# A change to a kernel

A Trainium2 kernel in Tile for eight cores. Each change is traced through the code before it is run; then its result is given, and at the end why.

## The inputs

From the reference program:

~~~python
kernel_name = 'mk_seq_postln_d1_jaxref_r8_c81600'
~~~

The reference program's inputs, by name, type and shape, before any split over the cores:

~~~text
L0_attn_x: bfloat16 [32, 256, 128]
L0_attn_Wq: bfloat16 [512, 128]
L0_attn_Wk: bfloat16 [512, 128]
L0_attn_Wv: bfloat16 [1024, 128]
L0_ffn_w1_w: bfloat16 [512, 128]
L0_ffn_w1_s: bfloat16 [512]
L0_ffn_w2_w: bfloat16 [512, 128]
L0_ffn_w2_s: bfloat16 [512]
L0_ffn_h1_w: bfloat16 [512, 512]
L0_ffn_h1_s: bfloat16 [512]
L0_ffn_h2_w: bfloat16 [512, 512]
L0_ffn_h2_s: bfloat16 [512]
L0_ffn_w3_w: bfloat16 [128, 512]
L0_ffn_w3_s: bfloat16 [128]
~~~

## The kernel

This version passes the check below.

~~~python
from concourse import bass, mybir
from concourse.libnrt import (
    PhysicalAddress,
    get_dma_mask_from_physical,
    logical_to_physical_core_id,
)
from concourse.masks import make_identity
AF = mybir.ActivationFunctionType
ALU = mybir.AluOpType
BF = mybir.dt.bfloat16
F32 = mybir.dt.float32
ET = mybir.EngineType
B, H, EPS = 4, 8, 1e-5
GROUPS = ((0, 1, 2), (3, 4, 5), (6, 7))
BANK = 2048
WARM = 18
ORDER = """
QK_0_0_0/v/0 QK_0_0_3/v/1 QK_0_0_1/s/2 QK_0_1_3/v/3 V_0_0_0/s/4 QK_0_1_1/v/5 V_1_1_1/s/0 V_0_1_0/s/6 V_0_1_1/s/1
V_1_0_1/v/2 QK_0_0_2/s/3 QK_0_1_0/v/4 V_2_0_1/v/5 S_1_3/-/6,0 QK_1_1_3/s/1 QK_1_0_3/v/2 S_0_1/-/4,3 FH_0_1/-/
QK_0_1_2/v/7 QK_1_1_2/s/6 PV_1_2_0/-/5 QK_1_1_1/v/2 QK_1_0_0/v/1 S_0_0/-/0,7 V_1_1_0/v/4 V_2_1_1/s/3 S_1_1/-/5,6
V_0_0_1/s/2 V_2_1_0/v/0 PV_0_0_1/-/1 V_1_0_0/v/7 QK_1_0_1/v/3 S_0_3/-/4,5 PV_0_0_0/-/0 QK_1_1_0/s/6 QK_1_0_2/s/2
S_0_2/-/1,7 PV_0_2_0/-/4 FH_0_3/-/ S_1_0/-/5,3 PV_0_2_1/-/6 V_2_0_0/s/0 S_1_2/-/2,4 PV_1_2_1/-/1 PV_0_1_0/-/7
FH_1_3/-/ PV_0_1_1/-/6 PV_1_0_0/-/5 PV_1_0_1/-/3 HS_0_0/-/0 S_2_3/-/2,7 PV_1_1_0/-/6 HS_0_1/-/ HS_0_2/-/ LNA_0/-/
PV_1_1_1/-/5 PV_2_2_0/-/3 S_2_2/-/7,2 S_2_1/-/6,4 HS_1_0/-/1 HS_1_1/-/ LNB_0/-/ HS_1_2/-/ LNA_1/-/ PV_2_2_1/-/2
S_2_0/-/3,7 PV_2_1_0/-/0 LNB_1/-/ X1T_0/s/4 V_3_0_0/s/6 FH_1_0/-/ S_3_0/-/5,2 PV_2_1_1/-/3 FH_1_1/-/ PV_2_0_1/-/7
PV_2_0_0/-/4 X1T_1/s/1 L0_0_1/-/6,5 V_3_1_1/s/3 FH_0_0/-/ V_3_1_0/s/2 L0_1_1/-/1,7 L0_0_0/-/0,4 HS_2_0/-/3 V_3_0_1/s/6
S_3_1/-/2,5 HS_2_1/-/ S_3_2/-/1,6 HS_2_2/-/ FH_0_2/-/ PV_3_0_0/-/2 PV_3_0_1/-/7 L0_1_0/-/0,1 S_3_3/-/4,5 PV_3_1_1/-/6
FH_1_2/-/ LNA_2/-/ PV_3_1_0/-/2 HS_3_0/-/7 PV_3_2_1/-/0 PV_3_2_0/-/5 H1_0_2/-/4 H1_0_3/-/6 LNB_2/-/ H1_0_0/-/1
HS_3_1/-/ FLAG/-/ HS_3_2/-/ LNA_3/-/ X1T_2/v/5 H1_0_1/-/3 FLAGPE/-/1 FLAGV/-/ LNB_3/-/ L0_2_0/-/6,5 L0_2_1/-/0,1 IF/-/
X1T_3/s/3 H2_0_1/-/4 L0_3_0/-/6,3 L0_3_1/-/5,7 H2_0_0/-/0 H2_0_2/-/1 H2_0_3/-/6 H1_1_2/-/1 H1_1_3/-/6 H1_1_0/-/7
H1_1_1/-/1
"""
def input_shard_spec():
    return {"L0_attn_x": (("core_a", "core_b", "hbm"), None, None)}
def kernel(tc, ins, outs):
    nc = tc.nc
    out = outs[0]
    x = ins["L0_attn_x"]
    with (
        tc.sbuf_pool(name="const", bufs=1) as cp,
        tc.sbuf_pool(name="work", bufs=2) as wp,
        tc.sbuf_pool(name="pt", bufs=6) as pp,
        tc.psum_pool(name="psum", bufs=1) as ps,
    ):
        uid = [0]
        def bank(b, shape, dt=F32):
            uid[0] += 1
            return ps.tile(shape, dt, name=f"ps{uid[0]}", tag=f"ps{uid[0]}", offset=b * BANK)
        xT = cp.tile([128, B, 256], BF, name="xT")
        xn = cp.tile([128, B, 2, 128], BF, name="xn")
        wqn = cp.tile([128, 4, 128], BF, name="wqn")
        wkn = cp.tile([128, 4, 128], BF, name="wkn")
        wqT = cp.tile([128, 512], BF, name="wqT")
        wkT = cp.tile([128, 512], BF, name="wkT")
        wvT = cp.tile([128, 8, 128], BF, name="wvT")
        wr = [cp.tile([128, 512], BF, name="w1r"), cp.tile([128, 512], BF, name="w2r")]
        hr = [cp.tile([128, 4, 512], BF, name="h1r"), cp.tile([128, 4, 512], BF, name="h2r")]
        w3r = cp.tile([128, 4, 128], BF, name="w3r")
        w1T = cp.tile([128, 512], BF, name="w1T")
        w2T = cp.tile([128, 512], BF, name="w2T")
        h1T = cp.tile([128, 4, 512], BF, name="h1T")
        h2T = cp.tile([128, 4, 512], BF, name="h2T")
        w3T = cp.tile([128, 4, 128], BF, name="w3T")
        srow = [cp.tile([128, n], BF, name=f"srow{i}") for i, n in enumerate((512, 512, 512, 512, 128))]
        def dmaT(o, i):
            nc.sync.dma_start(out=o, in_=i, transpose=True)
        nc.sync.dma_start(out=wqn[:], in_=ins["L0_attn_Wq"].rearrange("(p c) d -> p c d", c=4))
        nc.scalar.dma_start(out=wkn[:], in_=ins["L0_attn_Wk"].rearrange("(p c) d -> p c d", c=4))
        dmaT(xT[:, 0:2].rearrange("d b n -> d (b n)"), x[0:2].rearrange("b n d -> (b n) d"))
        dmaT(wvT[:].rearrange("i c d -> i (c d)"), ins["L0_attn_Wv"][:, :])
        dmaT(xT[:, 2:4].rearrange("d b n -> d (b n)"), x[2:4].rearrange("b n d -> (b n) d"))
        ident = cp.tile([128, 128], BF, name="ident")
        make_identity(nc, ident[:])
        kc = cp.tile([128, 4, 2], F32, name="kc")
        nc.gpsimd.memset(kc[:, :, 0:1], EPS)
        nc.gpsimd.memset(kc[:, :, 1:2], -0.5)
        ones = cp.tile([128, 1], BF, name="ones")
        nc.gpsimd.memset(ones[:], 1.0)
        V = cp.tile([128, B, 2, 8, 129], BF, name="V")
        nc.gpsimd.memset(V[:, :, :, :, 128:129].rearrange("p b m h o -> p (b m h) o"), 1.0)
        nc.sync.dma_start(out=xn[:], in_=x.rearrange("b (p j) d -> p b j d", p=128))
        for i, n in enumerate(("w1", "w2", "h1", "h2", "w3")):
            sn = ins[f"L0_ffn_{n}_s"]
            nc.sync.dma_start(out=srow[i][:], in_=sn.rearrange("(a o) -> a o", a=1).to_broadcast([128, sn.shape[0]]))
        dmaT(wr[0][:], ins["L0_ffn_w1_w"][:, :])
        dmaT(wr[1][:], ins["L0_ffn_w2_w"][:, :])
        for i, n in enumerate(("h1", "h2")):
            dmaT(hr[i][:], ins[f"L0_ffn_{n}_w"][:, :])
        dmaT(w3r[:], ins["L0_ffn_w3_w"][:, :])
        g = nc.gpsimd
        def fold_w():
            g.tensor_scalar(out=srow[0][:], in0=srow[0][:], scalar1=0.5, scalar2=None, op0=ALU.mult)
            g.tensor_tensor(out=w1T[:], in0=wr[0][:], in1=srow[0][:], op=ALU.mult)
            g.tensor_tensor(out=w2T[:], in0=wr[1][:], in1=srow[1][:], op=ALU.mult)
        def fold_h(i, ic):
            g.tensor_tensor(out=(h1T, h2T)[i][:, ic, :], in0=hr[i][:, ic, :], in1=srow[2 + i][:], op=ALU.mult)
        def fold_w3():
            g.tensor_tensor(out=w3T[:], in0=w3r[:], in1=srow[4][:].unsqueeze(1).to_broadcast([128, 4, 128]), op=ALU.mult)
        def evac(o, i, eng):
            if eng == "v":
                nc.vector.tensor_copy(out=o, in_=i)
            else:
                nc.scalar.copy(out=o, in_=i)
        QT = cp.tile([128, 4, B, 256], BF, name="QT")
        KT = cp.tile([128, 4, B, 256], BF, name="KT")
        x1 = cp.tile([128, B, 2, 128], BF, name="x1")
        x1T = cp.tile([128, B, 2, 128], BF, name="x1T")
        y = cp.tile([128, B, 2, 128], BF, name="y")
        recv = cp.tile([128, B, 7, 256], BF, name="recv")
        R = cp.tile([128, B, 2, 8, 1], F32, name="R")
        def fl(t):
            return t.rearrange("p b j d -> p (b j) d")
        def fl2(t):
            return t.rearrange("p b j d -> p (b j d)")
        def xq(half):
            return xT[:, 2 * half : 2 * half + 2, :].rearrange("d b (p j) -> d b j p", j=2)
        def xk(half):
            return xT[:, 2 * half : 2 * half + 2, :].rearrange("d b n -> d (b n)")
        def qk1(w, half, c, eng, bk):
            wT, dst = ((wqT, QT), (wkT, KT))[w]
            t = bank(bk, [128, 512])
            nc.tensor.matmul(t[:], lhsT=wT[:, 128 * c : 128 * c + 128], rhs=(xk, xq)[w == 0](half), start=True, stop=True)
            evac(dst[:, c, 2 * half : 2 * half + 2].rearrange("p b n -> p (b n)"), t[:], eng)
        def v1(b, mb, k, eng, bk):
            t = bank(bk, [128, 4, 128])
            nc.tensor.matmul(t[:].rearrange("p c d -> p (c d)"), lhsT=xT[:, b, 128 * mb : 128 * mb + 128],
                             rhs=wvT[:, 4 * k : 4 * k + 4].rearrange("p c d -> p (c d)"), start=True, stop=True)
            evac(V[:, b, mb, 4 * k : 4 * k + 4, 0:128], t[:], eng)
        def ln_stats(srcs):
            n = len(srcs)
            st = wp.tile([128, 4, 6], F32, tag="st", name="st", bufs=4)
            mv = wp.tile([128, 4, 2], F32, tag="mv", name="mv", bufs=4)
            rs = wp.tile([128, 4, 1], F32, tag="rs", name="rs", bufs=4)
            for j in range(n):
                nc.vector.bn_stats(out=st[:, j, :], in_=srcs[j])
            for j in range(n):
                nc.vector.bn_aggr(out=mv[:, j, :], in_=st[:, j, :])
            nc.gpsimd.tensor_tensor(out=rs[:, 0:n], in0=mv[:, 0:n, 1:2], in1=kc[:, 0:n, 0:1], op=ALU.add)
            nc.gpsimd.tensor_tensor(out=rs[:, 0:n], in0=rs[:, 0:n], in1=kc[:, 0:n, 1:2], op=ALU.pow)
            return mv, rs
        def ln_apply(srcs, dsts, mv, rs):
            for j in range(len(srcs)):
                nc.vector.tensor_scalar(out=dsts[j], in0=srcs[j], scalar1=mv[:, j, 0:1], scalar2=rs[:, j],
                                        op0=ALU.subtract, op1=ALU.mult)
        pts, zs, accs, lns = {}, {}, {}, {}
        def scores(b, c, banks):
            ts = [bank(k, [128, 2, 256]) for k in banks]
            for mb in range(2):
                for hh in range(2):
                    sl = slice(64 * hh, 64 * hh + 64)
                    nc.tensor.matmul(ts[hh][:, mb, :], lhsT=KT[sl, c, b, 128 * mb : 128 * mb + 128],
                                     rhs=QT[sl, c, b, :], start=True, stop=True)
            pt = pp.tile([128, 2, 2, 256], BF, tag="pt", name="pt")
            for hh in range(2):
                nc.scalar.activation(out=pt[:, hh], in_=ts[hh][:], func=AF.Exp)
            pts[b, c] = pt
        def pv(b, gi, nb, bk):
            g = GROUPS[gi]
            n = len(g)
            if b not in zs:
                zs[b] = wp.tile([128, 2, 8, 128], BF, tag="z", name="z", bufs=3)
            t = bank(bk, [128, 3, 129])
            for s, h in enumerate(g):
                for mb in range(2):
                    nc.tensor.matmul(t[:, s, :], lhsT=pts[b, h // 2][:, h % 2, mb, 128 * nb : 128 * nb + 128],
                                     rhs=V[:, b, mb, h, :], start=(mb == 0), stop=(mb == 1))
            r = R[:, b, nb, g[0] : g[0] + n]
            nc.vector.reciprocal(out=r, in_=t[:, 0:n, 128:129])
            nc.vector.tensor_tensor(out=zs[b][:, nb, g[0] : g[0] + n, :], in0=t[:, 0:n, 0:128],
                                    in1=r.to_broadcast([128, n, 128]), op=ALU.mult)
        def headsum(b, gi, bk=None):
            if gi == 0:
                accs[b] = bank(bk, [128, 2, 128])
                nc.tensor.matmul(accs[b][:], lhsT=ident[:], rhs=xn[:, b], start=True, stop=False)
            for h in GROUPS[gi]:
                nc.tensor.matmul(accs[b][:], lhsT=ident[:], rhs=zs[b][:, :, h, :], start=False, stop=(h == H - 1))
        def acc(b):
            return [accs[b][:, j, :] for j in range(2)]
        def ln1_a(b):
            lns[b] = ln_stats(acc(b))
        def ln1_b(b):
            ln_apply(acc(b), [x1[:, b, j, :] for j in range(2)], *lns[b])
        g0 = [wp.tile([128, 4, 512], BF, tag="g0", name=f"g0{i}") for i in range(2)]
        g1 = [wp.tile([128, 4, 512], BF, tag="g1", name=f"g1{i}") for i in range(2)]
        g2 = [wp.tile([128, 4, 512], BF, tag="g2", name=f"g2{i}") for i in range(2)]
        def x1t(b, eng, bk):
            t = bank(bk, [128, 2, 128], BF)
            for j in range(2):
                nc.tensor.transpose(t[:, j, :], x1[:, b, j, :], ident[:])
            evac(x1T[:, b], t[:], eng)
        def l0(b, c, banks):
            rhs = x1T[:, b].rearrange("p j d -> p (j d)")
            ta = bank(banks[0], [128, 2, 256])
            tb = bank(banks[1], [128, 2, 256])
            for t, w in ((ta, w1T), (tb, w2T)):
                for k in range(2):
                    o = 128 * (2 * c + k)
                    nc.tensor.matmul(t[:, k, :], lhsT=w[:, o : o + 128], rhs=rhs, start=True, stop=True)
            th = wp.tile([128, 2, 256], F32, tag="th", name="th", bufs=3)
            nc.scalar.activation(out=th[:], in_=ta[:], func=AF.Tanh)
            sl = wp.tile([128, 2, 256], F32, tag="sl", name="sl", bufs=3)
            nc.vector.scalar_tensor_tensor(out=sl[:], in0=th[:], scalar=1.0, in1=ta[:], op0=ALU.add, op1=ALU.mult)
            cols = slice(256 * (b % 2), 256 * (b % 2) + 256)
            nc.vector.tensor_tensor(out=g0[b // 2][:, 2 * c : 2 * c + 2, cols], in0=sl[:], in1=tb[:], op=ALU.mult)
        def lh(half, src, dst, wT, oc, bk):
            t = bank(bk, [128, 512])
            for ic in range(4):
                nc.tensor.matmul(t[:], lhsT=wT[:, ic, 128 * oc : 128 * oc + 128], rhs=src[half][:, ic, :],
                                 start=(ic == 0), stop=(ic == 3))
            nc.scalar.activation(out=dst[half][:, oc, :], in_=t[:], func=AF.Gelu)
        def h2_cols(lo, hi, banks):
            for o, bk in zip((0, 2), banks):
                t = bank(bk, [128, 2, hi - lo])
                for k in range(2):
                    for ic in range(4):
                        nc.tensor.matmul(t[:, k, :], lhsT=h2T[:, ic, 128 * (o + k) : 128 * (o + k) + 128],
                                         rhs=g1[1][:, ic, lo:hi], start=(ic == 0), stop=(ic == 3))
                nc.scalar.activation(out=g2[1][:, o : o + 2, lo:hi], in_=t[:], func=AF.Gelu)
        def l3(blocks, bk):
            t = bank(bk, [128, len(blocks), 128])
            for i, (b, j) in enumerate(blocks):
                tb = 2 * (b % 2) + j
                nc.tensor.matmul(t[:, i, :], lhsT=ident[:], rhs=x1[:, b, j, :], start=True, stop=False)
                for ic in range(4):
                    nc.tensor.matmul(t[:, i, :], lhsT=g2[b // 2][:, ic, 128 * tb : 128 * tb + 128],
                                     rhs=w3T[:, ic, :], start=False, stop=(ic == 3))
            srcs = [t[:, i, :] for i in range(len(blocks))]
            return srcs, blocks, ln_stats(srcs)
        def ln2_b(st):
            srcs, blocks, mr = st
            ln_apply(srcs, [y[:, b, j, :] for b, j in blocks], *mr)
        def store(b):
            nc.sync.dma_start(out=out[b].rearrange("(p j) d -> p (j d)", p=128),
                              in_=y[:, b].rearrange("p j d -> p (j d)"))
        fi = cp.tile([1, 1], mybir.dt.int32, name="fi")
        f3 = cp.tile([128, 1], BF, name="f3")
        fps = []
        def flag_rows():
            Rf = R[:].rearrange("p a b c o -> p (a b c o)")
            f1 = wp.tile([128, 64], F32, tag="f1", name="f1")
            f2 = wp.tile([128, 64], F32, tag="f2", name="f2")
            nc.vector.tensor_scalar(out=f1[:], in0=Rf, scalar1=1e-24, scalar2=None, op0=ALU.is_ge)
            nc.vector.scalar_tensor_tensor(out=f2[:], in0=Rf, scalar=1e24, in1=f1[:], op0=ALU.is_le, op1=ALU.mult)
            nc.vector.tensor_reduce(out=f3[:], in_=f2[:], axis=mybir.AxisListType.X, op=ALU.min)
        def flag_count(bk):
            fps.append(bank(bk, [1, 1]))
            nc.tensor.matmul(fps[0][:], lhsT=f3[:], rhs=ones[:], start=True, stop=True)
        def flag_value():
            nc.vector.tensor_scalar(out=fi[:], in0=fps[0][:], scalar1=127.5, scalar2=None, op0=ALU.is_lt)
        def exact_attention(b, c, z):
            qs = wp.tile([128, 256], BF, tag="qs", name="qs")
            ks = wp.tile([128, 256], BF, tag="ks", name="ks")
            nc.vector.tensor_copy(out=qs[:], in_=QT[:, bass.ds(c, 1), bass.ds(b, 1), :].rearrange("p c b n -> p (c b n)"))
            nc.vector.tensor_copy(out=ks[:], in_=KT[:, bass.ds(c, 1), bass.ds(b, 1), :].rearrange("p c b n -> p (c b n)"))
            for hh in range(2):
                sl, h = slice(64 * hh, 64 * hh + 64), bass.ds(2 * c + hh, 1)
                for nb in range(2):
                    t = bank(0, [128, 256])
                    nc.tensor.matmul(t[:], lhsT=qs[sl, 128 * nb : 128 * nb + 128], rhs=ks[sl, :], start=True, stop=True)
                    nm = wp.tile([128, 1], F32, tag="nm", name="nm")
                    nc.vector.tensor_reduce(out=nm[:], in_=t[:], axis=mybir.AxisListType.X, op=ALU.max)
                    nc.vector.tensor_scalar(out=nm[:], in0=nm[:], scalar1=-1.0, scalar2=None, op0=ALU.mult)
                    pn = wp.tile([128, 256], BF, tag="pn", name="pn")
                    nc.scalar.activation(out=pn[:], in_=t[:], func=AF.Exp, bias=nm[:, 0:1])
                    tt = bank(1, [128, 2, 128], BF)
                    for mb in range(2):
                        nc.tensor.transpose(tt[:, mb, :], pn[:, 128 * mb : 128 * mb + 128], ident[:])
                    pm = wp.tile([128, 2, 128], BF, tag="pm", name="pm")
                    nc.vector.tensor_copy(out=pm[:], in_=tt[:])
                    o = bank(2, [128, 129])
                    for mb in range(2):
                        nc.tensor.matmul(o[:], lhsT=pm[:, mb, :], rhs=V[:, bass.ds(b, 1), mb, h, :].rearrange("p b h d -> p (b h d)"),
                                         start=(mb == 0), stop=(mb == 1))
                    r = wp.tile([128, 1], F32, tag="rr", name="rr")
                    nc.vector.reciprocal(out=r[:], in_=o[:, 128:129])
                    nc.vector.tensor_scalar(out=z[:, nb, h, :].rearrange("p h d -> p (h d)"), in0=o[:, 0:128], scalar1=r[:, 0:1], scalar2=None, op0=ALU.mult)
        def exact_x1():
            with tc.For_i(0, B, 1) as b:
                z = wp.tile([128, 2, 8, 128], BF, tag="z", name="z", bufs=3)
                with tc.For_i(0, 4, 1) as c:
                    exact_attention(b, c, z)
                a = bank(3, [128, 2, 128])
                nc.tensor.matmul(a[:], lhsT=ident[:], rhs=xn[:, bass.ds(b, 1)].rearrange("p b j d -> p (b j) d"), start=True, stop=False)
                for h in range(H):
                    nc.tensor.matmul(a[:], lhsT=ident[:], rhs=z[:, :, h, :], start=False, stop=(h == H - 1))
                srcs = [a[:, j, :] for j in range(2)]
                ln_apply(srcs, [x1[:, bass.ds(b, 1), j, :].rearrange("p b d -> p (b d)") for j in range(2)], *ln_stats(srcs))
        outv = out.rearrange("(r b) (p j) d -> b p r (j d)", b=B, p=128)
        chunks = (((0, 0, 2), (1, 0, 2)), ((2, 0, 2),), ((3, 0, 1), (3, 1, 2)))
        def gather(cc, k, part=None):
            pieces = chunks[k] if part is None else chunks[k][part : part + 1]
            last = part is None or part == len(chunks[k]) - 1
            for arm in tc.SwitchCoreId([ET.Pool, ET.SP]):
                me = arm.logical % 8
                base = arm.logical - me
                p0 = logical_to_physical_core_id(base, arm.node_id_4, trn_type="TRN2")
                if me == 0:
                    if not last:
                        continue
                    if k == 0:
                        cc.wait_entry_barrier(synchronizes=[recv[:]])
                    tot = 0
                    for r in range(1, 8):
                        src = logical_to_physical_core_id(base + r, arm.node_id_4, trn_type="TRN2")
                        tot += len(chunks[k]) * bin(get_dma_mask_from_physical(src, p0)).count("1")
                    bsl = sorted({p[0] for p in chunks[k]})
                    cc.wait_inc(cc.sems[k], tot, acquire=[recv[:, b] for b in bsl])
                    for b in bsl:
                        nc.sync.dma_start(out=outv[b][:, 1:8, :], in_=recv[:, b])
                else:
                    pa0 = PhysicalAddress.from_phys(p0, node_id=arm.node_id_4)
                    m = get_dma_mask_from_physical(arm.pa.phys, p0)
                    for b, j0, j1 in pieces:
                        cc.remote_dma(recv[:, b, me - 1, 128 * j0 : 128 * j1], y[:, b, j0:j1].rearrange("p j d -> p (j d)"),
                                      remote_sem=cc.sems[k], pid=pa0.pnc, routing_id=pa0.rid, dma_engine_mask=m)
        with tc.manual_schedule(engines={ET.PE, ET.Activation, ET.DVE, ET.Pool}):
            warm = bank(7, [128, 128])
            for _ in range(WARM):
                nc.tensor.matmul(warm[:], lhsT=ident[:], rhs=ident[:], start=True, stop=True)
            fold_w()
            def wtrans(src, dst, bk):
                t = bank(bk, [128, 8, 128], BF)
                for c in range(4):
                    nc.tensor.transpose(t[:, c, :], src[:, c, :], ident[:])
                d = dst[:].rearrange("d (p c) -> d c p", c=4)
                evac(d[:, 0:2], t[:, 0:2], "s")
                evac(d[:, 2:4], t[:, 2:4], "v")
            wtrans(wqn, wqT, 6)
            wtrans(wkn, wkT, 7)
            def exact_path():
                exact_x1()
                for b in range(3):
                    x1t(b, "v", 4)
                    for c in range(2):
                        l0(b, c, (5, 6))
                for oc in range(4):
                    lh(0, g0, g1, h1T, oc, oc)
            pieces = {
                "QK": lambda a, e, k: qk1(a[1], a[0], a[2], e, k[0]),
                "V": lambda a, e, k: v1(a[0], a[1], a[2], e, k[0]),
                "S": lambda a, e, k: scores(a[0], a[1], k),
                "PV": lambda a, e, k: pv(a[0], a[1], a[2], k[0]),
                "HS": lambda a, e, k: headsum(a[0], a[1], *k),
                "LNA": lambda a, e, k: ln1_a(a[0]),
                "LNB": lambda a, e, k: ln1_b(a[0]),
                "FH": lambda a, e, k: fold_h(a[0], a[1]),
                "X1T": lambda a, e, k: x1t(a[0], e, k[0]),
                "L0": lambda a, e, k: l0(a[0], a[1], k),
                "H1": lambda a, e, k: lh(a[0], g0, g1, h1T, a[1], k[0]),
                "H2": lambda a, e, k: lh(a[0], g1, g2, h2T, a[1], k[0]),
                "FLAG": lambda a, e, k: flag_rows(),
                "FLAGPE": lambda a, e, k: flag_count(k[0]),
                "FLAGV": lambda a, e, k: flag_value(),
            }
            order = [item.split("/") for item in ORDER.split()]
            order = [(n.split("_")[0], [int(v) for v in n.split("_")[1:]], e, [int(v) for v in k.split(",") if v]) for n, e, k in order]
            cut = [n for n, *_ in order].index("IF")
            for n, a, e, k in order[:cut]:
                pieces[n](a, e, k)
            flag = nc.values_load(fi[0:1, 0:1], min_val=0, max_val=1)
            with tc.collective(replica_groups=[list(range(8))], shared_outs=[recv[:]], sems=len(chunks)) as cc:
                with tc.If(flag > 0, preferred_fallthrough_block=False):
                    exact_path()
                for n, a, e, k in order[cut + 1 :]:
                    pieces[n](a, e, k)
                fold_w3()
                last = [k[0] for n, a, e, k in order[-4:]]
                free = [k for k in range(8) if k not in last] + last
                s01 = l3([(0, 0), (0, 1), (1, 0), (1, 1)], free[0])
                h2_cols(0, 256, free[1:3])
                ln2_b(s01)
                store(0)
                store(1)
                gather(cc, 0)
                h2_cols(256, 384, free[3:5])
                s2 = l3([(2, 0), (2, 1)], free[5])
                h2_cols(384, 512, free[6:8])
                s30 = l3([(3, 0)], free[1])
                ln2_b(s2)
                store(2)
                gather(cc, 1)
                ln2_b(s30)
                gather(cc, 2, 0)
                s31 = l3([(3, 1)], free[2])
                ln2_b(s31)
                store(3)
                gather(cc, 2, 1)
~~~

## The check

Each version is built for the chip and then run in the instruction-level simulator with its race detector on. The run must end, and the outputs must be finite and agree with the reference within bounds. A version can fail by a data race, a semaphore race, a deadlock, NaN or inf, wrong values, a read of memory that it has not written, or a refusal by the build. The simulator fills memory that was never written with NaN and refuses most reads of bytes that still belong to an earlier tile. Tile gives a tile its slot at its first write; tiles of one tag take their slots in the order in which the code first writes them, while other ready work may be reordered; a deadlock over slots is found when the kernel is built.

## Change 1, to the kernel above

~~~diff
--- before.py
+++ after.py
@@ -15,21 +15,22 @@
 BANK = 2048
 WARM = 18
 ORDER = """
-QK_0_0_0/v/0 QK_0_0_3/v/1 QK_0_0_1/s/2 QK_0_1_3/v/3 V_0_0_0/s/4 QK_0_1_1/v/5 V_1_1_1/s/0 V_0_1_0/s/6 V_0_1_1/s/1
-V_1_0_1/v/2 QK_0_0_2/s/3 QK_0_1_0/v/4 V_2_0_1/v/5 S_1_3/-/6,0 QK_1_1_3/s/1 QK_1_0_3/v/2 S_0_1/-/4,3 FH_0_1/-/
-QK_0_1_2/v/7 QK_1_1_2/s/6 PV_1_2_0/-/5 QK_1_1_1/v/2 QK_1_0_0/v/1 S_0_0/-/0,7 V_1_1_0/v/4 V_2_1_1/s/3 S_1_1/-/5,6
-V_0_0_1/s/2 V_2_1_0/v/0 PV_0_0_1/-/1 V_1_0_0/v/7 QK_1_0_1/v/3 S_0_3/-/4,5 PV_0_0_0/-/0 QK_1_1_0/s/6 QK_1_0_2/s/2
-S_0_2/-/1,7 PV_0_2_0/-/4 FH_0_3/-/ S_1_0/-/5,3 PV_0_2_1/-/6 V_2_0_0/s/0 S_1_2/-/2,4 PV_1_2_1/-/1 PV_0_1_0/-/7
-FH_1_3/-/ PV_0_1_1/-/6 PV_1_0_0/-/5 PV_1_0_1/-/3 HS_0_0/-/0 S_2_3/-/2,7 PV_1_1_0/-/6 HS_0_1/-/ HS_0_2/-/ LNA_0/-/
-PV_1_1_1/-/5 PV_2_2_0/-/3 S_2_2/-/7,2 S_2_1/-/6,4 HS_1_0/-/1 HS_1_1/-/ LNB_0/-/ HS_1_2/-/ LNA_1/-/ PV_2_2_1/-/2
-S_2_0/-/3,7 PV_2_1_0/-/0 LNB_1/-/ X1T_0/s/4 V_3_0_0/s/6 FH_1_0/-/ S_3_0/-/5,2 PV_2_1_1/-/3 FH_1_1/-/ PV_2_0_1/-/7
-PV_2_0_0/-/4 X1T_1/s/1 L0_0_1/-/6,5 V_3_1_1/s/3 FH_0_0/-/ V_3_1_0/s/2 L0_1_1/-/1,7 L0_0_0/-/0,4 HS_2_0/-/3 V_3_0_1/s/6
-S_3_1/-/2,5 HS_2_1/-/ S_3_2/-/1,6 HS_2_2/-/ FH_0_2/-/ PV_3_0_0/-/2 PV_3_0_1/-/7 L0_1_0/-/0,1 S_3_3/-/4,5 PV_3_1_1/-/6
-FH_1_2/-/ LNA_2/-/ PV_3_1_0/-/2 HS_3_0/-/7 PV_3_2_1/-/0 PV_3_2_0/-/5 H1_0_2/-/4 H1_0_3/-/6 LNB_2/-/ H1_0_0/-/1
-HS_3_1/-/ FLAG/-/ HS_3_2/-/ LNA_3/-/ X1T_2/v/5 H1_0_1/-/3 FLAGPE/-/1 FLAGV/-/ LNB_3/-/ L0_2_0/-/6,5 L0_2_1/-/0,1 IF/-/
-X1T_3/s/3 H2_0_1/-/4 L0_3_0/-/6,3 L0_3_1/-/5,7 H2_0_0/-/0 H2_0_2/-/1 H2_0_3/-/6 H1_1_2/-/1 H1_1_3/-/6 H1_1_0/-/7
-H1_1_1/-/1
+QK_0_0_0/v/0 QK_0_0_3/v/1 QK_0_1_0/s/2 QK_0_1_3/s/3 QK_0_0_1/v/4 FH_0_2/-/ V_0_1_1/v/5 S_1_0/-/6 S_0_0/-/0 V_3_0_1/v/2
+QK_0_1_1/v/4 QK_0_0_2/s/3 V_0_1_0/s/5 QK_0_1_2/v/2 V_0_0_0/v/6 QK_1_0_1/v/7 V_1_1_1/s/4 S_0_1/-/0 S_0_2/-/2
+QK_1_1_1/v/5 V_0_0_1/s/6 QK_1_1_2/v/4 V_1_1_0/v/7 PP_0_0/-/0 S_0_3/-/4 S_1_2/-/2 PP_0_1/-/6 V_1_0_1/s/0 PP_0_2/-/4
+PS_0_0/-/ PS_0_1/-/ PS_0_2/-/ V_2_0_1/s/1 S_1_3/-/2 S_1_1/-/6 V_1_0_0/v/0 V_2_0_0/v/1 QK_1_0_2/v/4 V_3_1_0/s/5
+PP_1_2/-/2 PS_0_3/-/ QK_1_1_0/s/0 QK_1_0_0/v/1 S_3_1/-/6 FH_0_1/-/ PP_1_1/-/4 S_2_2/-/2 S_2_1/-/6 V_2_1_0/s/0 LNA_0/-/
+PS_1_1/-/ V_3_1_1/v/1 PP_1_0/-/4 PS_1_0/-/ LNB_0/-/ V_2_1_1/s/2 S_2_0/-/6 S_3_0/-/0 PS_1_2/-/ QK_1_0_3/v/3 PP_2_1/-/4
+X1T_0/s/2 PS_1_3/-/ PP_2_0/-/6 L0_0_1/-/3,2 V_3_0_0/s/0 QK_1_1_3/s/1 FH_0_0/-/ S_3_2/-/4 LNA_1/-/ FH_0_3/-/ PS_2_0/-/
+PP_3_0/-/6 S_3_3/-/0 PP_3_1/-/2 LNB_1/-/ L0_0_0/-/4,5 S_2_3/-/0 FH_1_3/-/ PP_3_2/-/6 HS_3_0/-/2 X1T_1/s/3 PP_2_2/-/0
+HS_2_0/-/4 L0_1_1/-/3,5 FH_1_2/-/ HS_3_1/-/ L0_1_0/-/6,7 PS_2_1/-/ HS_3_2/-/ H1_0_1/-/0 FH_1_0/-/ FH_1_1/-/ LNA_3/-/
+FLAG/-/ H1_0_0/-/3 HS_2_1/-/ LNA_2/-/ LNB_3/-/ H1_1_0/-/5 FLAGPE/-/3 FLAGV/-/ LNB_2/-/ H1_1_1/-/1 X1T_3/v/5 IF/-/
+H2_0_0/-/6 X1T_2/v/7 L0_3_1/-/0,1 H2_0_1/-/2 L0_2_0/-/3,4 L0_2_1/-/5,0 L0_3_0/-/7,2 H2_1_1/-/1 FW3/-/ L3_0/-/3
+H2_1_0/-/6 H1_2_1/-/4 L3_1/-/5 LNC_0/-/ H1_2_0/-/2 H1_3_1/-/4 H2_2_1/-/1 H1_3_0/-/2 LNC_1/-/ H2_2_0/-/4 LND_0/-/
+H2J_0_1/-/0 H2J_0_0/-/1 L3_2/-/7 H2J_1_1/-/4 H2J_1_0/-/6 L3J_0/-/3 L3J_1/-/4 LND_1/-/ GA_0/-/ LNC_2/-/ LNCJ_0/-/
+LNCJ_1/-/ LND_2/-/ GA_1/-/ LNDJ_0/-/ GA_2/-/ LNDJ_1/-/ GA_3/-/
 """
+HEADSUM = (4, 4, 1, 0)
 def input_shard_spec():
     return {"L0_attn_x": (("core_a", "core_b", "hbm"), None, None)}
 def kernel(tc, ins, outs):
@@ -89,8 +90,7 @@
         dmaT(w3r[:], ins["L0_ffn_w3_w"][:, :])
         g = nc.gpsimd
         def fold_w():
-            g.tensor_scalar(out=srow[0][:], in0=srow[0][:], scalar1=0.5, scalar2=None, op0=ALU.mult)
-            g.tensor_tensor(out=w1T[:], in0=wr[0][:], in1=srow[0][:], op=ALU.mult)
+            g.scalar_tensor_tensor(out=w1T[:], in0=wr[0][:], scalar=0.5, in1=srow[0][:], op0=ALU.mult, op1=ALU.mult)
             g.tensor_tensor(out=w2T[:], in0=wr[1][:], in1=srow[1][:], op=ALU.mult)
         def fold_h(i, ic):
             g.tensor_tensor(out=(h1T, h2T)[i][:, ic, :], in0=hr[i][:, ic, :], in1=srow[2 + i][:], op=ALU.mult)
@@ -106,7 +106,7 @@
         x1 = cp.tile([128, B, 2, 128], BF, name="x1")
         x1T = cp.tile([128, B, 2, 128], BF, name="x1T")
         y = cp.tile([128, B, 2, 128], BF, name="y")
-        recv = cp.tile([128, B, 7, 256], BF, name="recv")
+        recv = cp.tile([128, 7, B, 256], BF, name="recv")
         R = cp.tile([128, B, 2, 8, 1], F32, name="R")
         def fl(t):
             return t.rearrange("p b j d -> p (b j) d")
@@ -143,37 +143,63 @@
                 nc.vector.tensor_scalar(out=dsts[j], in0=srcs[j], scalar1=mv[:, j, 0:1], scalar2=rs[:, j],
                                         op0=ALU.subtract, op1=ALU.mult)
         pts, zs, accs, lns = {}, {}, {}, {}
-        def scores(b, c, banks):
-            ts = [bank(k, [128, 2, 256]) for k in banks]
+        def scores(b, c, bk):
+            t = bank(bk, [128, 2, 2, 256])
             for mb in range(2):
                 for hh in range(2):
                     sl = slice(64 * hh, 64 * hh + 64)
-                    nc.tensor.matmul(ts[hh][:, mb, :], lhsT=KT[sl, c, b, 128 * mb : 128 * mb + 128],
+                    nc.tensor.matmul(t[:, hh, mb, :], lhsT=KT[sl, c, b, 128 * mb : 128 * mb + 128],
                                      rhs=QT[sl, c, b, :], start=True, stop=True)
             pt = pp.tile([128, 2, 2, 256], BF, tag="pt", name="pt")
-            for hh in range(2):
-                nc.scalar.activation(out=pt[:, hh], in_=ts[hh][:], func=AF.Exp)
+            nc.scalar.activation(out=pt[:], in_=t[:], func=AF.Exp)
             pts[b, c] = pt
-        def pv(b, gi, nb, bk):
+        def pv(b, gi, bk):
             g = GROUPS[gi]
             n = len(g)
             if b not in zs:
                 zs[b] = wp.tile([128, 2, 8, 128], BF, tag="z", name="z", bufs=3)
-            t = bank(bk, [128, 3, 129])
-            for s, h in enumerate(g):
-                for mb in range(2):
-                    nc.tensor.matmul(t[:, s, :], lhsT=pts[b, h // 2][:, h % 2, mb, 128 * nb : 128 * nb + 128],
-                                     rhs=V[:, b, mb, h, :], start=(mb == 0), stop=(mb == 1))
-            r = R[:, b, nb, g[0] : g[0] + n]
-            nc.vector.reciprocal(out=r, in_=t[:, 0:n, 128:129])
-            nc.vector.tensor_tensor(out=zs[b][:, nb, g[0] : g[0] + n, :], in0=t[:, 0:n, 0:128],
-                                    in1=r.to_broadcast([128, n, 128]), op=ALU.mult)
+            t = bank(bk, [128, 2, 512])
+            for nb in range(2):
+                for s, h in enumerate(g):
+                    for mb in range(2):
+                        nc.tensor.matmul(t[:, nb, 129 * s : 129 * s + 129],
+                                         lhsT=pts[b, h // 2][:, h % 2, mb, 128 * nb : 128 * nb + 128],
+                                         rhs=V[:, b, mb, h, :], start=(mb == 0), stop=(mb == 1))
+            o = t[:, :, 0 : 129 * n].rearrange("p b (s d) -> p b s d", d=129)
+            r = R[:, b, :, g[0] : g[0] + n]
+            nc.vector.reciprocal(out=r, in_=o[:, :, :, 128:129])
+            nc.vector.tensor_tensor(out=zs[b][:, :, g[0] : g[0] + n, :], in0=o[:, :, :, 0:128],
+                                    in1=r.to_broadcast([128, 2, n, 128]), op=ALU.mult)
+        zps = {}
+        def poolsum(b, i):
+            z, g = zs[b], nc.gpsimd
+            if HEADSUM[b] == 1:
+                if i == 0:
+                    zps[b] = wp.tile([128, 2, 4, 128], BF, tag="zp", name="zp")
+                g.tensor_tensor(out=zps[b][:, :, 2 * i : 2 * i + 2], in0=z[:, :, 4 * i : 4 * i + 2], in1=z[:, :, 4 * i + 2 : 4 * i + 4], op=ALU.add)
+                return
+            if i == 0:
+                zps[b] = wp.tile([128, 2, 4, 128], F32, tag="zq", name="zq")
+            q = zps[b]
+            if i < 2:
+                g.tensor_tensor(out=q[:, :, 2 * i : 2 * i + 2], in0=z[:, :, 4 * i : 4 * i + 2], in1=z[:, :, 4 * i + 2 : 4 * i + 4], op=ALU.add)
+            elif i == 2:
+                g.tensor_tensor(out=q[:, :, 0:2], in0=q[:, :, 0:2], in1=q[:, :, 2:4], op=ALU.add)
+            else:
+                a = wp.tile([128, 2, 128], F32, tag="acc", name="acc")
+                g.tensor_tensor(out=a[:], in0=q[:, :, 0, :], in1=q[:, :, 1, :], op=ALU.add)
+                g.tensor_tensor(out=a[:], in0=a[:], in1=xn[:, b], op=ALU.add)
+                accs[b] = a
         def headsum(b, gi, bk=None):
             if gi == 0:
                 accs[b] = bank(bk, [128, 2, 128])
                 nc.tensor.matmul(accs[b][:], lhsT=ident[:], rhs=xn[:, b], start=True, stop=False)
-            for h in GROUPS[gi]:
-                nc.tensor.matmul(accs[b][:], lhsT=ident[:], rhs=zs[b][:, :, h, :], start=False, stop=(h == H - 1))
+            if HEADSUM[b] == 1:
+                parts, end = [zps[b][:, :, k, :] for k in (2 * gi, 2 * gi + 1)], gi == 1
+            else:
+                parts, end = [zs[b][:, :, h, :] for h in GROUPS[gi]], gi == 2
+            for k, z in enumerate(parts):
+                nc.tensor.matmul(accs[b][:], lhsT=ident[:], rhs=z, start=False, stop=(end and k == len(parts) - 1))
         def acc(b):
             return [accs[b][:, j, :] for j in range(2)]
         def ln1_a(b):
@@ -202,20 +228,16 @@
             nc.vector.scalar_tensor_tensor(out=sl[:], in0=th[:], scalar=1.0, in1=ta[:], op0=ALU.add, op1=ALU.mult)
             cols = slice(256 * (b % 2), 256 * (b % 2) + 256)
             nc.vector.tensor_tensor(out=g0[b // 2][:, 2 * c : 2 * c + 2, cols], in0=sl[:], in1=tb[:], op=ALU.mult)
-        def lh(half, src, dst, wT, oc, bk):
-            t = bank(bk, [128, 512])
-            for ic in range(4):
-                nc.tensor.matmul(t[:], lhsT=wT[:, ic, 128 * oc : 128 * oc + 128], rhs=src[half][:, ic, :],
-                                 start=(ic == 0), stop=(ic == 3))
-            nc.scalar.activation(out=dst[half][:, oc, :], in_=t[:], func=AF.Gelu)
-        def h2_cols(lo, hi, banks):
-            for o, bk in zip((0, 2), banks):
-                t = bank(bk, [128, 2, hi - lo])
-                for k in range(2):
-                    for ic in range(4):
-                        nc.tensor.matmul(t[:, k, :], lhsT=h2T[:, ic, 128 * (o + k) : 128 * (o + k) + 128],
-                                         rhs=g1[1][:, ic, lo:hi], start=(ic == 0), stop=(ic == 3))
-                nc.scalar.activation(out=g2[1][:, o : o + 2, lo:hi], in_=t[:], func=AF.Gelu)
+        def hidden(src, dst, wT, b, op, bk, lo=0, hi=256):
+            cols = slice(256 * (b % 2) + lo, 256 * (b % 2) + hi)
+            t = bank(bk, [128, 2, hi - lo])
+            for k in range(2):
+                o = 128 * (2 * op + k)
+                for ic in range(4):
+                    nc.tensor.matmul(t[:, k, :], lhsT=wT[:, ic, o : o + 128], rhs=src[b // 2][:, ic, cols],
+                                     start=(ic == 0), stop=(ic == 3))
+            nc.scalar.activation(out=dst[b // 2][:, 2 * op : 2 * op + 2, cols], in_=t[:], func=AF.Gelu)
+        ln2 = {}
         def l3(blocks, bk):
             t = bank(bk, [128, len(blocks), 128])
             for i, (b, j) in enumerate(blocks):
@@ -225,10 +247,14 @@
                     nc.tensor.matmul(t[:, i, :], lhsT=g2[b // 2][:, ic, 128 * tb : 128 * tb + 128],
                                      rhs=w3T[:, ic, :], start=False, stop=(ic == 3))
             srcs = [t[:, i, :] for i in range(len(blocks))]
-            return srcs, blocks, ln_stats(srcs)
-        def ln2_b(st):
-            srcs, blocks, mr = st
+            ln2[blocks[0]] = [srcs, blocks]
+        def ln2_a(key):
+            ln2[key].append(ln_stats(ln2[key][0]))
+        def ln2_b(key):
+            srcs, blocks, mr = ln2[key]
             ln_apply(srcs, [y[:, b, j, :] for b, j in blocks], *mr)
+            if key != (3, 0):
+                store(key[0])
         def store(b):
             nc.sync.dma_start(out=out[b].rearrange("(p j) d -> p (j d)", p=128),
                               in_=y[:, b].rearrange("p j d -> p (j d)"))
@@ -286,16 +312,16 @@
                 srcs = [a[:, j, :] for j in range(2)]
                 ln_apply(srcs, [x1[:, bass.ds(b, 1), j, :].rearrange("p b d -> p (b d)") for j in range(2)], *ln_stats(srcs))
         outv = out.rearrange("(r b) (p j) d -> b p r (j d)", b=B, p=128)
-        chunks = (((0, 0, 2), (1, 0, 2)), ((2, 0, 2),), ((3, 0, 1), (3, 1, 2)))
-        def gather(cc, k, part=None):
-            pieces = chunks[k] if part is None else chunks[k][part : part + 1]
-            last = part is None or part == len(chunks[k]) - 1
+        chunks = ([(0, 2, 0, 256)], [(2, 3, 0, 256)], [(3, 4, 0, 128), (3, 4, 128, 256)])
+        def gather(cc, i):
+            k, n = ((0, 0), (1, 0), (2, 0), (2, 1))[i]
+            b0, b1, c0, c1 = chunks[k][n]
             for arm in tc.SwitchCoreId([ET.Pool, ET.SP]):
                 me = arm.logical % 8
                 base = arm.logical - me
                 p0 = logical_to_physical_core_id(base, arm.node_id_4, trn_type="TRN2")
                 if me == 0:
-                    if not last:
+                    if n < len(chunks[k]) - 1:
                         continue
                     if k == 0:
                         cc.wait_entry_barrier(synchronizes=[recv[:]])
@@ -303,17 +329,16 @@
                     for r in range(1, 8):
                         src = logical_to_physical_core_id(base + r, arm.node_id_4, trn_type="TRN2")
                         tot += len(chunks[k]) * bin(get_dma_mask_from_physical(src, p0)).count("1")
-                    bsl = sorted({p[0] for p in chunks[k]})
-                    cc.wait_inc(cc.sems[k], tot, acquire=[recv[:, b] for b in bsl])
-                    for b in bsl:
-                        nc.sync.dma_start(out=outv[b][:, 1:8, :], in_=recv[:, b])
+                    cc.wait_inc(cc.sems[k], tot, acquire=[recv[:, :, b, :] for b in range(b0, b1)])
+                    for b in range(b0, b1):
+                        nc.sync.dma_start(out=outv[b][:, 1:8, :], in_=recv[:, :, b, :])
                 else:
                     pa0 = PhysicalAddress.from_phys(p0, node_id=arm.node_id_4)
                     m = get_dma_mask_from_physical(arm.pa.phys, p0)
-                    for b, j0, j1 in pieces:
-                        cc.remote_dma(recv[:, b, me - 1, 128 * j0 : 128 * j1], y[:, b, j0:j1].rearrange("p j d -> p (j d)"),
-                                      remote_sem=cc.sems[k], pid=pa0.pnc, routing_id=pa0.rid, dma_engine_mask=m)
-        with tc.manual_schedule(engines={ET.PE, ET.Activation, ET.DVE, ET.Pool}):
+                    ysrc = y[:].rearrange("p b j d -> p b (j d)")
+                    cc.remote_dma(recv[:, me - 1, b0:b1, c0:c1], ysrc[:, b0:b1, c0:c1],
+                                  remote_sem=cc.sems[k], pid=pa0.pnc, routing_id=pa0.rid, dma_engine_mask=m)
+        with tc.manual_schedule(engines={ET.PE, ET.Activation, ET.DVE, ET.Pool, ET.SP}):
             warm = bank(7, [128, 128])
             for _ in range(WARM):
                 nc.tensor.matmul(warm[:], lhsT=ident[:], rhs=ident[:], start=True, stop=True)
@@ -323,31 +348,33 @@
                 for c in range(4):
                     nc.tensor.transpose(t[:, c, :], src[:, c, :], ident[:])
                 d = dst[:].rearrange("d (p c) -> d c p", c=4)
-                evac(d[:, 0:2], t[:, 0:2], "s")
-                evac(d[:, 2:4], t[:, 2:4], "v")
+                evac(d[:, :, 0:64], t[:, 0:4, 0:64], "s")
+                evac(d[:, :, 64:128], t[:, 0:4, 64:128], "v")
             wtrans(wqn, wqT, 6)
             wtrans(wkn, wkT, 7)
-            def exact_path():
-                exact_x1()
-                for b in range(3):
-                    x1t(b, "v", 4)
-                    for c in range(2):
-                        l0(b, c, (5, 6))
-                for oc in range(4):
-                    lh(0, g0, g1, h1T, oc, oc)
             pieces = {
                 "QK": lambda a, e, k: qk1(a[1], a[0], a[2], e, k[0]),
                 "V": lambda a, e, k: v1(a[0], a[1], a[2], e, k[0]),
-                "S": lambda a, e, k: scores(a[0], a[1], k),
-                "PV": lambda a, e, k: pv(a[0], a[1], a[2], k[0]),
+                "S": lambda a, e, k: scores(a[0], a[1], k[0]),
+                "PP": lambda a, e, k: pv(a[0], a[1], k[0]),
+                "PS": lambda a, e, k: poolsum(a[0], a[1]),
                 "HS": lambda a, e, k: headsum(a[0], a[1], *k),
                 "LNA": lambda a, e, k: ln1_a(a[0]),
                 "LNB": lambda a, e, k: ln1_b(a[0]),
                 "FH": lambda a, e, k: fold_h(a[0], a[1]),
+                "FW3": lambda a, e, k: fold_w3(),
                 "X1T": lambda a, e, k: x1t(a[0], e, k[0]),
                 "L0": lambda a, e, k: l0(a[0], a[1], k),
-                "H1": lambda a, e, k: lh(a[0], g0, g1, h1T, a[1], k[0]),
-                "H2": lambda a, e, k: lh(a[0], g1, g2, h2T, a[1], k[0]),
+                "H1": lambda a, e, k: hidden(g0, g1, h1T, a[0], a[1], k[0]),
+                "H2": lambda a, e, k: hidden(g1, g2, h2T, a[0], a[1], k[0]),
+                "H2J": lambda a, e, k: hidden(g1, g2, h2T, 3, a[1], k[0], 128 * a[0], 128 * a[0] + 128),
+                "L3": lambda a, e, k: l3([(a[0], 0), (a[0], 1)], k[0]),
+                "L3J": lambda a, e, k: l3([(3, a[0])], k[0]),
+                "LNC": lambda a, e, k: ln2_a((a[0], 0)),
+                "LND": lambda a, e, k: ln2_b((a[0], 0)),
+                "LNCJ": lambda a, e, k: ln2_a((3, a[0])),
+                "LNDJ": lambda a, e, k: ln2_b((3, a[0])),
+                "GA": lambda a, e, k: gather(cc, a[0]),
                 "FLAG": lambda a, e, k: flag_rows(),
                 "FLAGPE": lambda a, e, k: flag_count(k[0]),
                 "FLAGV": lambda a, e, k: flag_value(),
@@ -360,28 +387,9 @@
             flag = nc.values_load(fi[0:1, 0:1], min_val=0, max_val=1)
             with tc.collective(replica_groups=[list(range(8))], shared_outs=[recv[:]], sems=len(chunks)) as cc:
                 with tc.If(flag > 0, preferred_fallthrough_block=False):
-                    exact_path()
+                    exact_x1()
+                    for n, a, e, k in order[:cut]:
+                        if n in ("X1T", "L0", "H1"):
+                            pieces[n](a, e, k)
                 for n, a, e, k in order[cut + 1 :]:
                     pieces[n](a, e, k)
-                fold_w3()
-                last = [k[0] for n, a, e, k in order[-4:]]
-                free = [k for k in range(8) if k not in last] + last
-                s01 = l3([(0, 0), (0, 1), (1, 0), (1, 1)], free[0])
-                h2_cols(0, 256, free[1:3])
-                ln2_b(s01)
-                store(0)
-                store(1)
-                gather(cc, 0)
-                h2_cols(256, 384, free[3:5])
-                s2 = l3([(2, 0), (2, 1)], free[5])
-                h2_cols(384, 512, free[6:8])
-                s30 = l3([(3, 0)], free[1])
-                ln2_b(s2)
-                store(2)
-                gather(cc, 1)
-                ln2_b(s30)
-                gather(cc, 2, 0)
-                s31 = l3([(3, 1)], free[2])
-                ln2_b(s31)
-                store(3)
-                gather(cc, 2, 1)
~~~

### Trace

1. Hunks in diff order.
 - ORDER is replaced; PV becomes PP, and PS, L3, L3J, LNC, LND, LNCJ, LNDJ, H2J, FW3 and GA appear. `HEADSUM = (4, 4, 1, 0)` is new.
 - `fold_w` uses one Pool `scalar_tensor_tensor`, without the write back to `srow[0]`.
 - `recv` becomes [128, 7, B, 256].
 - `scores` and `pv` each use one PSUM tile two banks wide.
 - `poolsum` is new: dict `zps`, tags `zp`, `zq`, `acc`. `headsum` branches on HEADSUM.
 - `lh`/`h2_cols` become `hidden`. `l3`, `ln2_a`, `ln2_b` communicate through dict `ln2`; the store moves into `ln2_b`.
 - `chunks` and `gather` change slicing. SP joins the manual schedule.
 - `wtrans` splits by columns. The exact path replays the X1T, L0 and H1 entries. The tail moves into ORDER.

2. `fold_w`: `in0=wr[0]`, `in1=srow[0]`, scalar 0.5, all in SBUF as Pool requires. The value is (w·0.5)·s, as before. `srow[0]` has no other reader, so dropping its rescale loses nothing. The Trainium skill does not say whether Pool has this two-op form; no printed line refuses it.

3. Scores: [128, 2, 2, 256] in F32 is 4096 bytes, two banks. `t[:, hh, mb, :]` puts hh=0 (rows 0-63) in bank bk and hh=1 (rows 64-127) in bank bk+1. Could the two row tiles collide in one bank? The PSUM page makes different row tiles in one bank at the same time an error; here hh is the bank index, so each row tile keeps its own bank. S entries use 6, 0, 2, 4, so the highest reaches bank 7. Closed.

4. `pv`: [128, 2, 512] is two banks, nb choosing the bank. The last head of a three-head group ends at 129·3 = 387 ≤ 512, so every matmul output stays in one bank. Each start clears the bits of already finished slots in the bank, not their data. `o[:, :, :, 0:128]` has strides 512, 129, 1, three free dimensions; the broadcast `r` has 8, 1, 0. The Vector engine's three-dimensional pattern holds both, and only `in0` is in PSUM. Legal.

5. pt slots (6), following ORDER: S_1_0, S_0_0, S_0_1, S_0_2, then PP_0_0 frees S_0_0; S_0_3 and S_1_2 follow, for five live. PP_0_1 and PP_0_2 leave S_1_0 and S_1_2. S_1_3 and S_1_1 make four; PP_1_2 frees S_1_3. S_3_1 comes next, PP_1_1 frees S_1_2, then S_2_2 and S_2_1 make five. PP_1_0 frees two, and S_2_0 and S_3_0 restore five. Slots come from a free pool, so a long-lived S_1_0 does not block. No exhaustion.

6. Operands of the first PP entries: PP_0_0 needs heads 0-2, hence S_0_0, S_0_1, V_0_0_0 and V_0_1_0, all earlier. PP_0_2 needs S_0_3, V_0_0_1 and V_0_1_1, all earlier. PP_1_2 needs S_1_3, V_1_0_1 and V_1_1_1, all earlier. PP_1_1 needs S_1_1, S_1_2 and V_1_x_0, all earlier.

7. `poolsum` for b=0, HEADSUM 4. PS_0_0: `if i == 0:` creates `zps[0]` with tag `zq`, then writes q[0:2] from heads 0-3. PS_0_1 writes q[2:4] from heads 4-7. PS_0_2 folds q[0:2] with q[2:4]. PS_0_3 adds the two remaining parts and `xn`, and sets `accs[0]`. LNA_0 comes later and reads that SBUF tile. The heads needed come from PP_0_0 to PP_0_2, all before PS_0_0. Correct.

8. `poolsum` for b=1. Does ORDER also give i=0 first? The printed entries around it are `PP_1_1/-/4 S_2_2/-/2 S_2_1/-/6 V_2_1_0/s/0 LNA_0/-/`, then `PS_1_1/-/ V_3_1_1/v/1 PP_1_0/-/4 PS_1_0/-/`. PS_1_1 is first. As data this is sensible: i=1 reads heads 4-7, written by PP_1_1 and PP_1_2. The code, however, is:
 `if i == 0: zps[b] = wp.tile(..., tag="zq", ...)`
 `q = zps[b]`.
 With b=1, i=1: HEADSUM[1] is 4, so the first branch is skipped; i is not 0, so no tile is created; then `zps[1]` is looked up.

9. Could `zps[1]` exist already? `zps = {}` is a plain dict. The writers are the two `if i == 0` assignments, both keyed by b. Before PS_1_1 the calls are PS_0_0, PS_0_1, PS_0_2 and PS_0_3, so only key 0 is present. `headsum` only reads it. No earlier PS_1_0 stands in ORDER; the only one follows PP_1_0. The loop `for n, a, e, k in order[:cut]` keeps list order, and `pieces["PS"]` passes `a[0], a[1]` = 1, 1. The lookup raises KeyError 1 while the kernel is being traced, before any instruction is scheduled. Even if the lookup were survived, PS_1_0 would make a new tile and lose the i=1 half.

10. b=2 has PS_2_0 then PS_2_1, so its `zp` tile is created first; HS_2_0 and HS_2_1 each read a pair already written. b=3 uses zs directly.

11. Space: the new tags cost 2·2048 + 2·4096 + 2·1024 = 14336 bytes. Const is about 91 KB, pt 12 KB and work about 55 KB before the growth, roughly 171 KB in all against about 208 KiB. Closed.

12. `hidden`: [128, 2, 256] is one bank and its two groups run in sequence. The replay contains X1T_0, L0_0_x, X1T_1, L0_1_x, the H1_0 and H1_1 entries and X1T_3, while blocks 2 and the remainder of 3 run after IF on the corrected `x1`. No stale value.

13. `gather`: chunk 0 sends one DMA of b 0-1, chunk 2 sends two. `tot` multiplies by `len(chunks[k])`, that is 1, 1, 2, matching the sends. `recv[:, me - 1, b0:b1, c0:c1]` matches `ysrc[:, b0:b1, c0:c1]` in shape. GA_0 follows LND_0 and LND_1, and GA_2 follows LNDJ_0. Counts agree.

14. Ranking: step 8 is certain on every schedule and precedes simulation. The Pool form in step 2 is only an open point, and it too would be a refusal at build. The forecast is that the build stops at PS_1_1 with a missing key in `zps`, so no run takes place.

Verdict before the run: the build refuses it (chance of passing: 4 in 100).

### Result

The version was refused by the build.

~~~text
ValueError: I-192: Engine Pool is invalid for TensorScalarPtr instruction. Must be DVE. A scalar_tensor_tensor runs only on the Vector engine (DVE), and the compiler refuses the program. Use nc.vector.scalar_tensor_tensor
~~~

## Trying a fix

The message, I-192, refuses a TensorScalarPtr instruction on Pool: `scalar_tensor_tensor` runs only on DVE. In `fold_w` the name `g` is `nc.gpsimd`, and the change replaced two Pool calls by one `g.scalar_tensor_tensor`; it is the only such call on Pool. Step 2 left that form open and ranked it below step 8. A repair can form (w·0.5)·s with instructions Pool accepts. The earlier pair does so; a DVE call would also be legal but would put a wait for `wr[0]` ahead of the `wtrans` copies. Step 8's fault stands behind this one: ORDER puts PS_1_1 before PS_1_0, so `zps[1]` is read before it exists. The tile can be made at the first call for a block, whichever half that is.

~~~diff
--- before.py
+++ after.py
@@ -91,5 +91,6 @@
         g = nc.gpsimd
         def fold_w():
-            g.scalar_tensor_tensor(out=w1T[:], in0=wr[0][:], scalar=0.5, in1=srow[0][:], op0=ALU.mult, op1=ALU.mult)
+            g.tensor_scalar(out=srow[0][:], in0=srow[0][:], scalar1=0.5, scalar2=None, op0=ALU.mult)
+            g.tensor_tensor(out=w1T[:], in0=wr[0][:], in1=srow[0][:], op=ALU.mult)
             g.tensor_tensor(out=w2T[:], in0=wr[1][:], in1=srow[1][:], op=ALU.mult)
         def fold_h(i, ic):
@@ -179,5 +180,5 @@
                 g.tensor_tensor(out=zps[b][:, :, 2 * i : 2 * i + 2], in0=z[:, :, 4 * i : 4 * i + 2], in1=z[:, :, 4 * i + 2 : 4 * i + 4], op=ALU.add)
                 return
-            if i == 0:
+            if b not in zps:
                 zps[b] = wp.tile([128, 2, 4, 128], F32, tag="zq", name="zq")
             q = zps[b]
~~~

The Pool pair already passed in the kernel above, and 0.5 scales bf16 exactly. With `if b not in zps`, PS_1_1 makes the tile and PS_1_0 fills its other half, both before PS_1_2. Two `zq` tiles fit the two slots of the work pool, so space is unchanged. The remaining risk is a further fault in the unrun parts: the four-dimensional PSUM reads in `pv`, the two-bank activation, or SP in the manual schedule. Passing is likelier than not. Chance of passing: 72 in 100.

The patched version passed the check.

The run confirms that the build accepts the patched version and its outputs pass; it was not run on a chip. The patch cures the fault, giving up the single fused Pool operation. Neither hunk ran alone, so `if b not in zps` is not proven separately. The `zp` branch still has `if i == 0`, safe while PS_2_0 comes first. "Step 2 left that form open and ranked it below step 8": the ranking is step 14's.

## Why change 1 failed

The message gives the rule: a `scalar_tensor_tensor` runs only on the Vector engine, and the changed `fold_w` called it on Pool. Before the change, two separate Pool operations kept `fold_w` within what Pool takes. The second fault, shown by the code and by no message, has its own rule: state shared by two halves must be created before, or by, whichever half is called first. Before the change there was no `poolsum`.

On a chip. The build refuses this version, so no program exists and nothing reaches a chip.

The trace in hindsight. The outcome was reached by the wrong cause. Steps 8 and 9 decided it, on a missing key that the message does not show. That fault is real by the code and mended in the patched version, but that it would have stopped the build next was not run.

Step 14 is false: "the build stops at PS_1_1". The build stopped on the Pool instruction, which step 14 ranked as "only an open point". `fold_w()` is called before the loop over `order[:cut]`, so the lookup of step 9 was never reached. Step 2 met the right line and left it open; the message settles it as refused.

Step 6 is incomplete: PP_1_1 also needs V_1_0_1 and V_1_1_1 for heads 4 and 5, both earlier. The 14336 bytes of new tags in step 11 and the slot counts in step 5 recount correctly. The total in step 11 is slightly low: its own parts add to about 172 KB, not 171, which still fits.

To carry over. When a change fuses two Pool operations into one `scalar_tensor_tensor`, check first that Pool accepts that instruction, and rank faults that the build raises while it runs the kernel's code by the order in which their lines are called. When an order table is rewritten, check that state created under `if i == 0` is met at i = 0 first.
